# A change to a kernel

A Trainium2 kernel in raw Bass for eight cores. Each change is traced through the code before it is run; then its result is given, and at the end why.

## The inputs

From the reference program:

~~~python
kernel_name = 'mk_adj_resnorm_d1_adj_r2_6a1ece'
_drawn_inputs = setup_inputs
def setup_inputs(seed: int=0):
    np.random.seed(seed)
    _w = jnp.asarray
    def _rec_inputs():
        import jax
        import jax.numpy as jnp
        _gk = jax.random.key(seed)
        x = -9.806e-05 + 1 * jax.random.normal(jax.random.fold_in(_gk, 1), (8192, 128), jnp.float32)
        _a = jax.random.bernoulli(jax.random.fold_in(_gk, 2), 0.00195312, (8192, 8192))
        _a = jnp.logical_or(_a, jnp.eye(8192, dtype=bool))
        _af = _a.astype(jnp.float32)
        adj = _af
        return (x, adj)
    x, adj = _rec_inputs()
    def _L0_gnn_setup():
        import jax, jax.numpy as jnp
        import numpy as np
        N, F_IN, HEADS, F_OUT = (2048, 128, 4, 32)
        DENSITY = 0.05
        key = jax.random.key(seed)
        k_x, k_adj, k_w, k_as, k_ad, k_b = jax.random.split(key, 6)
        x = jax.random.normal(k_x, (N, F_IN), dtype=jnp.float32)
        adj = (jax.random.uniform(k_adj, (N, N)) < DENSITY).astype(jnp.float32)
        adj = jnp.maximum(adj, jnp.eye(N, dtype=jnp.float32))
        weight = jax.random.normal(k_w, (HEADS * F_OUT, F_IN), dtype=jnp.float32) * 0.1
        att_src = jax.random.normal(k_as, (1, HEADS, F_OUT), dtype=jnp.float32) * 0.1
        att_dst = jax.random.normal(k_ad, (1, HEADS, F_OUT), dtype=jnp.float32) * 0.1
        bias = jax.random.normal(k_b, (HEADS * F_OUT,), dtype=jnp.float32) * 0.1
        return {'x': x, 'adj_matrix': adj, 'weight': weight, 'att_src': att_src, 'att_dst': att_dst, 'bias': bias}
    _L0_gnn_all = _L0_gnn_setup()
    _L0_gnn_in = {k: v for k, v in _L0_gnn_all.items() if k in ('weight', 'att_src', 'att_dst', 'bias')}
    del _L0_gnn_all
    return {'x': x, 'adj': adj, 'L0_gnn_weight': _L0_gnn_in['weight'], 'L0_gnn_att_src': _L0_gnn_in['att_src'], 'L0_gnn_att_dst': _L0_gnn_in['att_dst'], 'L0_gnn_bias': _L0_gnn_in['bias']}
def setup_inputs(seed=0):
    import zlib
    import numpy as np
    out = dict(_drawn_inputs(seed))
    spreads = {}
    factors = {}
    for name, (base, spread) in spreads.items():
        noise = np.random.default_rng([zlib.crc32(name.encode()), seed]).standard_normal(out[name].shape)
        drawn = base * np.exp(spread * noise) if base else spread * noise
        out[name] = jnp.asarray(drawn.astype(out[name].dtype))
    for name, factor in factors.items():
        out[name] = (out[name] * factor).astype(out[name].dtype)
    return out
~~~

## The kernel

This version passes the check below. Parts that the changes do not touch are left out, as marked.

~~~python
import numpy as np
import concourse.bass as bass
from concourse import mybir
from contextlib import ExitStack
F32 = mybir.dt.float32
F16 = mybir.dt.float16
F8 = mybir.dt.float8e4
I32 = mybir.dt.int32
ALU = mybir.AluOpType
ACT = mybir.ActivationFunctionType
AX = mybir.AxisListType
CORES = 8
P = 128
UT = 2
def gat_residual_layernorm(nc, xT, x_own, adj, weights, att_cols, bias, out):
    FEAT, N = xT.shape
    OWN = x_own.shape[0]
    HEADS = 4
    PASSES = 2
    HP = HEADS // PASSES
    FO = FEAT // HEADS
    TILES = N // P
    BLKS = OWN // P
    UNITS = TILES // UT
    TOTAL = PASSES * UNITS
    VW = FO + 1
    PW = 2 * VW
    HALF = HP * PW
    RW = HP * VW
    SETS = HP + 1
    ROW = HEADS * VW
    BANK = 512
    MAXIMA = HEADS + 2
    HBANK = 4
    HBANKS = 4
    HSTEP = BANK // 2
    NMASK = 9
    EDGE = [1, 3]
    CH = 4
    CHUNKS = TILES // CH
    PART_TILES = [4, 4] + [8] * (TILES // 8 - 1) + [8] * (TILES // 8) * (PASSES - 1)
    PARTS = len(PART_TILES)
    PART_START = [sum(PART_TILES[:n]) for n in range(PARTS + 1)]
    PART_UNIT = [t // UT for t in PART_START]
    PART_OF = [max(n for n in range(PARTS) if PART_UNIT[n] <= k) for k in range(PASSES * (TILES // UT))]
    WIDE = max(PART_TILES)
    FIRST = PART_TILES[0]
    QC = FIRST * HP
    QU = UT * HP
    NF = 2
    NV = 3
    CAST_FROM = 10
    XLOADS = [512, 512, 1024, 1024, 1024, 1024, 1024, 1024, 512, 512]
    X_AHEAD = 3
    S_EARLY = 14
    DCOLS = ROW + HEADS
    SIGN_SHIFT = 3
    FLAG = 2.0 ** -5
    TOP = 2.0 ** 15
    EPS = 1e-5
    PAIRS = [(j, h) for h in range(HP) for j in range(UT)]
    DBC_AFTER = [1, 2]
    PIECE = BANK
    NEGATED_EARLY = 2
    EARLY_COMPARES = ((4, 0, 0), (5, 0, 1), (6, 1, 0), (7, 1, 1), (8, 2, 0), (9, 2, 1), (10, 3, 0), (11, 3, 1))
    EARLY_SIGNS = ((4, 0), (6, 0), (7, 1), (9, 1), (10, 2), (12, 2), (13, 3), (15, 3))
    FIRST_PACK = 13
    EARLY_UNITS = 4
    LEAD = 2
    ADJ_FIRST = 2
    X_BEFORE_ADJ = 6
    RES_BEHIND = 4
    ADJ_HALF = UNITS // 2
    WEIGHTS_AT = 10
    BIAS_AT = 26
    SUMS_AT = 1
    EARLY_SIGNED = 4
    FIRST_ENDS = 8
    ENDS_AT = 4
    WARM = 28
    WA_WARM = 8
    KEEP_WARM = 12
    GROUPS = [(0, 2), (2, 3), (5, 3)]
    SCALAR_NORMS = 2
    def vector_pairs(k):
        if k < UNITS:
            return PAIRS[:1] if k > 4 and k % 2 else PAIRS[:2]
        if k < UNITS + 5 or k >= TOTAL - 3:
            return PAIRS[:2]
        return PAIRS[:1] if k < UNITS + 14 or k % 2 else PAIRS[:2]
    def scalar_pairs(k):
        return [p for p in PAIRS if p not in vector_pairs(k)]
    ctx = ExitStack()
    with ctx:
        def sb(name, shape, dt):
            return ctx.enter_context(nc.sbuf_tensor(name, shape, dt))
        def sem(name):
            return ctx.enter_context(nc.semaphore(name))
# ... lines 99 to 101 left out
        def adj_unit(u):
            return adj_low[:, u, :, :] if u < ADJ_HALF else adj_high[:, u - ADJ_HALF, :, :]
# ... lines 104 to 106 left out
        d_bc = sb("d_bc", [P, HEADS, OWN], F32)
# ... lines 108 to 112 left out
        x_res = sb("x_res", [P, BLKS, FEAT], F32)
# ... lines 114 to 120 left out
        bias_bc = sb("bias_bc", [P, FEAT], F32)
        SC = PASSES * TILES * HP
# ... lines 123 to 139 left out
        ones = sb("ones", [MAXIMA, P], F32)
        zeros16 = sb("zeros16", [P, P], F16)
        warm = sb("warm", [P, 2], F32)
        w_in = sb("w_in", [P, 2, FEAT], F32)
        w_rhs = sb("w_rhs", [P, DCOLS], F32)
        w_heads = w_rhs[:, 0:ROW].rearrange("p (h v) -> p h v", h=HEADS)
        head_of = sb("head_of", [P, HEADS], F32)
        att_in = sb("att_in", [P, 2], F32)
        att = sb("att", [P, 2 * HEADS], F32)
        ps = ctx.enter_context(nc.psum_tensor("ps", [P, 8, BANK], F32))
        w_loaded = sem("w_loaded")
        att_loaded = sem("att_loaded")
        bias_loaded = sem("bias_loaded")
        res_loaded = sem("res_loaded")
        x_loaded = [sem(f"x_loaded{i}") for i in range(len(XLOADS))]
# ... lines 155 to 164 left out
        dbc_ready = sem("dbc_ready")
        dbc_scalar = sem("dbc_scalar")
        dbc_vector = sem("dbc_vector")
        h_ready = sem("h_ready")
        h_copied = sem("h_copied")
        s_copied = sem("s_copied")
        negated = sem("negated")
# ... lines 172 to 198 left out
        res_biased = sem("res_biased")
# ... lines 200 to 207 left out
        LAST = slice((PASSES - 1) * HP * FO, FEAT)
        def block_sums(b):
            return ps[:, b, 0:SETS * 2 * PW].rearrange("p (k c) -> p k c", k=SETS)
        def totals(own):
            return raw[:, own, HP, 0:RW].rearrange("p b (h v) -> p b h v", h=HP)
        def masked(own, k):
            return raw[:, own, 0:HP, k * VW:(k + 1) * VW]
        def weights_of(own, i):
            return (w_m[:, i * HP:(i + 1) * HP, own].rearrange("p h b -> p b h").unsqueeze(3)
                    .to_broadcast([P, own.stop - own.start, HP, VW]))
        def factors(n, t0, t1):
            return fbuf[:, n % NF, t0 * HP:t1 * HP, :, :].rearrange("p (t h) k v -> p t (h k v)", t=t1 - t0)
        block = ctx.enter_context(nc.Block())
        @block.sync
        def _(sp):
            sp.dma_start(att_in[:, :], att_cols).then_inc(att_loaded, 16)
            for i in range(len(XLOADS)):
                sp.dma_start(x_all[:, starts[i]:starts[i + 1]], xT[:, starts[i]:starts[i + 1]]).then_inc(x_loaded[i], 16)
            sp.dma_start(bias_bc[:, :], bias.partition_broadcast(P)).then_inc(bias_loaded, 16)
            sp.wait_ge(a_loaded[RES_BEHIND], 16)
            sp.dma_start(x_res[:, :, :], x_own.rearrange("(b p) f -> p b f", p=P)).then_inc(res_loaded, 16)
            out_t = out.rearrange("(b p) f -> p b f", p=P)
            scaled = 0
            for e, (b0, nb) in enumerate(GROUPS):
                if e < SCALAR_NORMS:
                    scaled += nb
                    sp.wait_ge(y_scaled, scaled)
                else:
                    sp.wait_ge(y_ready, e - SCALAR_NORMS + 1)
                sp.dma_start(out_t[:, b0:b0 + nb, :], y[:, b0:b0 + nb, :]).then_inc(out_stored, 16)
            sp.wait_ge(out_stored, 16 * len(GROUPS))
        @block.tensor
        def _(pe):
            def zero_products(n, bank):
                for _ in range(n):
                    nc.tensor.matmul(ps[:, bank, 0:P], zeros16[:, :], zeros16[:, :], start=True, stop=True)
            pe.wait_ge(zeros_ready, 1)
            zero_products(WARM, 1)
            pe.wait_ge(w_loaded, 16)
            pe.wait_ge(att_ready, 1)
            nc.tensor.matmul(ps[:, 0, 0:2 * HEADS], w_in[:, 0, :], att[:, :], start=True, stop=True).then_inc(wa_ready, 1)
            zero_products(WA_WARM, 1)
            pe.wait_ge(wa_copied, 1)
            def spread_target(i, bank):
                h, half = divmod(i, 2)
                nc.tensor.matmul(ps[:, bank, :], w_rhs[:, ROW + h:ROW + h + 1].to_broadcast([P, P]),
                                 x_all[:, half * PIECE:(half + 1) * PIECE], start=True, stop=True).then_inc(dbc_ready, 1)
            loads = 0
            for c in range(CHUNKS):
                while starts[loads] < (c + 1) * CH * P:
                    pe.wait_ge(x_loaded[loads], 16)
                    loads += 1
                if c >= HBANKS // 2:
                    pe.wait_ge(h_copied, c - HBANKS // 2 + 1)
                cols = DCOLS if c * CH < BLKS else ROW
                for j in range(CH):
                    t = c * CH + j
                    last = nc.tensor.matmul(ps[:, HBANK + (2 * c + j // 2) % HBANKS, j % 2 * HSTEP:j % 2 * HSTEP + cols],
                                            x_all[:, t * P:(t + 1) * P], w_rhs[:, 0:cols], start=True, stop=True)
                last.then_inc(h_ready, 1)
                if c in DBC_AFTER:
                    h = DBC_AFTER.index(c)
                    spread_target(2 * h, 2 - 2 * h)
                    spread_target(2 * h + 1, 3 - 2 * h)
            pe.wait_ge(dbc_scalar, 2)
            pe.wait_ge(dbc_vector, 2)
            spread_target(4, 2)
            pe.wait_ge(mx_ready, 1)
            nc.tensor.transpose(ps[0:MAXIMA, 0, 0:P], mx[:, :], ident[:, :]).then_inc(mxT_ready, 1)
            spread_target(5, 3)
            pe.wait_ge(diag_ready, 1)
            nc.tensor.matmul(ps[:, 1, 0:MAXIMA], ones[:, :], mx_diag[:, :], start=True, stop=True).then_inc(mxa_ready, 1)
            pe.wait_ge(h_copied, CHUNKS)
            spread_target(6, 6)
            spread_target(7, 7)
            zero_products(KEEP_WARM, 0)
            def open_block(i, b):
                if i:
                    pe.wait_ge(sums_out, b + 1)
                elif b == 2:
                    pe.wait_ge(dbc_scalar, 4)
                elif b == 6:
                    pe.wait_ge(dbc_vector, 3)
                elif b == 7:
                    pe.wait_ge(dbc_scalar, 5)
                nc.tensor.matmul(ps[:, b, 0:1], zeros16[:, :], zeros16[:, 0:1], start=True, stop=False, skip_group_check=True)
            def close_block(b):
                nc.tensor.matmul(ps[:, b, 0:1], zeros16[:, :], zeros16[:, 0:1],
                                 start=False, stop=True, skip_group_check=True).then_inc(sums_done, 1)
            def await_unit(k):
                if k < PART_UNIT[1]:
                    pe.wait_ge(first_lo, k + 1)
                elif k in PART_UNIT:
                    pe.wait_ge(lo_ready, PART_OF[k])
                pe.wait_ge(masks_ready, k + 1)
            def products(k, b):
                u = k % UNITS
# ... lines 305 to 333 left out
                    close_block(b)
        @block.scalar
        def _(act):
            act.dma_start(w_in[:, :, :], weights).then_inc(w_loaded, 16)
            act.wait_ge(consts_ready, 1)
            nc.scalar.activation(warm[:, 1:2], ident[:, 0:1], ACT.Exp)
            def sign(k, j, h):
                i, u = divmod(k, UNITS)
                at = (i * TILES + u * UT + j) * HP + h
                return nc.scalar.activation(mask8[:, k % NMASK, h, j, :], d_bc[:, i * HP + h, :],
                                            ACT.Sign, bias=s_all[:, at:at + 1], saturate=False)
            def copy_target(i, bank):
                h, half = divmod(i, 2)
                act.wait_ge(dbc_ready, i + 1)
                nc.scalar.copy(d_bc[:, h, half * PIECE:(half + 1) * PIECE], ps[:, bank, :]).then_inc(dbc_scalar, 1)
            turn = 0
            for c in range(CHUNKS):
                act.wait_ge(h_ready, c + 1)
                b0 = HBANK + 2 * c % HBANKS
                tiles = ps[:, b0:b0 + 2, :].rearrange("p b (t w) -> p (b t) w", t=2)
                if c * CH < BLKS:
                    nc.scalar.copy(d_col[:, :, c * CH:(c + 1) * CH].rearrange("p h t -> p t h"), tiles[:, :, ROW:DCOLS]).then_inc(dcol_copied, 1)
                nc.scalar.copy(hp[:, :, c * CH * RW:(c + 1) * CH * RW].rearrange("p s (t w) -> p t s w", t=CH),
                               tiles[:, :, 0:ROW].rearrange("p t (s w) -> p t s w", s=PASSES)).then_inc(h_copied, 1)
                if c in DBC_AFTER:
                    copy_target(2 * DBC_AFTER.index(c), 2 - 2 * DBC_AFTER.index(c))
                for at, k in EARLY_SIGNS:
                    if at == c:
                        j, h = scalar_pairs(k)[turn % 2]
                        act.wait_ge(s_copied, 2)
                        act.wait_ge(dbc_vector, h + 1)
                        act.wait_ge(dbc_scalar, h + 1)
                        last = sign(k, j, h)
                        if turn % 2:
                            last.then_inc(signs_ready, 1)
                        turn += 1
            copy_target(4, 2)
            copy_target(5, 3)
            act.wait_ge(shifted, 1)
            nc.scalar.activation(e12[:, 0:QC, 0], s_shift[:, 0:QC], ACT.Exp).then_inc(exps_ready, 1)
            nc.scalar.activation(e12[:, 0:QC, 1], s_shift[:, 0:QC], ACT.Exp, scale=0.2).then_inc(exps_ready, 1)
            def high_parts(n):
                if n >= NV:
                    act.wait_ge(units_done, PART_UNIT[n - NV + 1])
                act.wait_ge(f_ready, n)
                tiles = PART_TILES[n]
                nc.scalar.copy(vals[:, n % NV, 0, 0:tiles, :], factors(n, 0, tiles)).then_inc(hi_ready, 1)
            def signs(k):
                if k >= NMASK:
                    act.wait_ge(units_done, k - NMASK + 1)
                for j, h in scalar_pairs(k):
                    last = sign(k, j, h)
                last.then_inc(signs_ready, 1)
            def evacuate(b):
                act.wait_ge(sums_done, b + 1)
                nc.scalar.copy(raw[:, b, :, :], block_sums(b)).then_inc(sums_out, 1)
            for u in range(FIRST // UT):
                act.wait_ge(first_f, u + 1)
                nc.scalar.copy(vals[:, 0, 0, u * UT:(u + 1) * UT, :], factors(0, u * UT, (u + 1) * UT)).then_inc(first_hi, 1)
            copy_target(7, 7)
            act.wait_ge(shifted, 2)
            nc.scalar.activation(e12[:, QC:SC, 0], s_shift[:, QC:SC], ACT.Exp).then_inc(exps_ready, 1)
            nc.scalar.activation(e12[:, QC:SC, 1], s_shift[:, QC:SC], ACT.Exp, scale=0.2).then_inc(exps_ready, 1)
            high_parts(1)
            for k in range(EARLY_SIGNED, TOTAL):
                if k == UNITS:
                    act.wait_ge(dbc_vector, 3)
                signs(k)
                if k == EARLY_SIGNED:
                    high_parts(2)
                elif k + 3 in PART_UNIT[3:CAST_FROM]:
                    high_parts(PART_OF[k + 3])
                if k == WEIGHTS_AT + 1:
                    act.wait_ge(weights_shifted, 1)
                    nc.scalar.activation(w_m[:, :, :], w_m[:, :, :], ACT.Exp, scale=0.8).then_inc(weights_ready, 1)
                if k == UNITS + SUMS_AT:
                    for b in range(BLKS):
                        evacuate(b)
            def scale_group(e):
                b0, nb = GROUPS[e]
                act.wait_ge(nmean_ready, e + 1)
                for o in range(b0, b0 + nb):
                    nc.scalar.activation(y[:, o, :], y[:, o, :], ACT.Identity, bias=nmean[:, o:o + 1],
                                         scale=rstd[:, o:o + 1]).then_inc(y_scaled, 1)
# ... lines 418 to 425 left out
        def _(dve):
            steps = [0]
            def link(ins):
                steps[0] += 1
                ins.then_inc(dve_step, 1)
                dve.wait_ge(dve_step, steps[0])
            nc.vector.memset(zeros16[:, :], 0.0).then_inc(zeros_ready, 1)
            nc.vector.memset(ones[:, :], 1.0)
            nc.vector.memset(x_top[:, len(XLOADS):len(XLOADS) + 1], 1.0)
            dve.wait_ge(consts_ready, 1)
            dve.wait_ge(att_loaded, 16)
            for k in range(2):
                last = nc.vector.tensor_scalar(att[:, k * HEADS:(k + 1) * HEADS], head_of[:, :], att_in[:, k:k + 1], None, ALU.mult)
            last.then_inc(att_ready, 1)
            dve.wait_ge(w_loaded, 16)
            nc.vector.tensor_copy(w_heads[:, :, 0:FO], w_in[:, 1, :].rearrange("f (h v) -> f h v", h=HEADS))
            dve.wait_ge(wa_ready, 1)
            nc.vector.tensor_copy(w_heads[:, :, FO], ps[:, 0, 0:HEADS])
            nc.vector.tensor_copy(w_rhs[:, ROW:DCOLS], ps[:, 0, HEADS:2 * HEADS]).then_inc(wa_copied, 1)
            link(nc.vector.tensor_reduce(w_sum[:, :], w_in[:, 0, :], axis=AX.X, op=ALU.add, apply_absolute_value=True))
            nc.vector.tensor_scalar(mx[:, HEADS + 1:MAXIMA], w_sum[:, :], 1.0, None, ALU.max)
            s_tiles = s_all[:, :].rearrange("p (s t h) -> p s t h", s=PASSES, h=HP)
            s_in_hp = hq[:, :, FO].rearrange("p (s t h) -> p s t h", s=PASSES, h=HP)
            def largest_s(t0, t1, to):
                return nc.vector.tensor_reduce(s_part[:, :, to].rearrange("p (s h) -> p s h", s=PASSES),
                                               s_in_hp[:, :, t0:t1, :].rearrange("p s t h -> p s h t"), axis=AX.X, op=ALU.max)
# ... lines 452 to 458 left out
            def pack_unit(k):
                if k < UNITS:
                    dve.wait_ge(a_loaded[k], 16)
                dve.wait_ge(compared, k + 1)
                dve.wait_ge(signs_ready, k + 1)
                flags = mask_words[:, k % NMASK, :, :]
                adj_words = adj_unit(k % UNITS).rearrange("p j m -> p (j m)").bitcast(I32)
                nc.vector.scalar_tensor_tensor(flags, flags, SIGN_SHIFT,
                                               adj_words.unsqueeze(1).to_broadcast([P, HP, UT * OWN // 4]),
                                               ALU.logical_shift_right, ALU.bitwise_and).then_inc(masks_ready, 1)
            def negate_s(t0, t1, i):
                at = slice((i * TILES + t0) * HP, (i * TILES + t1) * HP)
                return nc.vector.tensor_scalar(neg_s[:, at], s_all[:, at], -1.0, None, ALU.mult)
            loads = 0
            for c in range(CHUNKS):
                while loads < len(XLOADS) and starts[loads] < min((c + X_AHEAD) * CH * P, N):
                    dve.wait_ge(x_loaded[loads], 16)
                    nc.vector.tensor_reduce(x_top[:, loads:loads + 1], x_all[:, starts[loads]:starts[loads + 1]], axis=AX.X,
                                            op=ALU.max, apply_absolute_value=True).then_inc(reduced, 1)
                    loads += 1
                dve.wait_ge(h_copied, c + 1)
                if c == CHUNKS - 1:
                    largest_s(S_EARLY * CH, TILES, 1).then_inc(reduced, 1)
                nc.vector.tensor_copy(s_tiles[:, :, c * CH:(c + 1) * CH, :], s_in_hp[:, :, c * CH:(c + 1) * CH, :]).then_inc(s_copied, 1)
                if c in DBC_AFTER:
                    h = DBC_AFTER.index(c)
                    dve.wait_ge(dbc_ready, 2 * h + 2)
                    nc.vector.tensor_copy(d_bc[:, h, PIECE:OWN], ps[:, 3 - 2 * h, :]).then_inc(dbc_vector, 1)
                if c == S_EARLY - 1:
                    largest_s(0, S_EARLY * CH, 0).then_inc(reduced, 1)
                if c == NEGATED_EARLY:
                    dve.wait_ge(s_copied, EARLY_UNITS * UT // CH)
                    negate_s(0, EARLY_UNITS * UT, 0).then_inc(negated, 1)
                for at, k, pair in EARLY_COMPARES:
                    if at == c:
                        dve.wait_ge(negated, 1)
                        j, h = vector_pairs(k)[pair]
                        dve.wait_ge(dbc_scalar, h + 1)
                        dve.wait_ge(dbc_vector, h + 1)
                        last = compare(k, [(j, h)])
                        if pair == len(vector_pairs(k)) - 1:
# ... lines 500 to 502 left out
                if c == CHUNKS - 2:
                    dve.wait_ge(reduced, len(XLOADS) + 1)
                    nc.vector.tensor_reduce(mx[:, HEADS:HEADS + 1], x_top[:, :], axis=AX.X, op=ALU.max)
            dve.wait_ge(reduced, len(XLOADS) + 2)
            nc.vector.tensor_reduce(mx[:, 0:HEADS], s_part[:, :, :], axis=AX.X, op=ALU.max).then_inc(mx_ready, 1)
            dve.wait_ge(s_copied, CHUNKS)
            negate_s(EARLY_UNITS * UT, TILES, 0)
            negate_s(0, TILES, 1).then_inc(negated, 1)
            dve.wait_ge(mxT_ready, 1)
            dve.wait_ge(scale_ready, 1)
# ... lines 513 to 515 left out
            def shift(maxima, t0, t1, passes):
                return nc.vector.tensor_tensor(
                    s_shift[:, :].rearrange("p (s t h) -> p s t h", s=PASSES, h=HP)[:, passes, t0:t1, :], s_tiles[:, passes, t0:t1, :],
                    maxima.rearrange("p (s h) -> p s h", s=PASSES)[:, passes, :].unsqueeze(2)
                    .to_broadcast([P, passes.stop - passes.start, t1 - t0, HP]), ALU.subtract)
            shift(ps[:, 1, 0:HEADS], 0, CH, slice(0, 1)).then_inc(shifted, 1)
            link(nc.vector.tensor_copy(mxa[:, :], ps[:, 1, 0:MAXIMA]))
            link(nc.vector.tensor_tensor(bound[:, :], mxa[:, HEADS:HEADS + 1], mxa[:, HEADS + 1:MAXIMA], ALU.mult))
# ... lines 524 to 532 left out
            def first_low_parts(u):
                tiles = slice(u * UT, (u + 1) * UT)
                dve.wait_ge(first_hi, u + 1)
                nc.vector.tensor_tensor(vals[:, 0, 1, tiles, :], factors(0, u * UT, (u + 1) * UT),
                                        vals[:, 0, 0, tiles, :], ALU.subtract).then_inc(first_lo, 1)
            first_low_parts(0)
            shift(mxa[:, 0:HEADS], CH, TILES, slice(0, 1))
            shift(mxa[:, 0:HEADS], 0, TILES, slice(1, PASSES)).then_inc(shifted, 1)
            first_low_parts(1)
            dve.wait_ge(dbc_ready, 7)
            nc.vector.tensor_copy(d_bc[:, 3, 0:PIECE], ps[:, 6, :]).then_inc(dbc_vector, 1)
            def low_parts(n):
                if n < CAST_FROM:
                    dve.wait_ge(hi_ready, n)
                else:
                    dve.wait_ge(hi_cast, 16 * (n - CAST_FROM + 1))
                tiles = PART_TILES[n]
                nc.vector.tensor_tensor(vals[:, n % NV, 1, 0:tiles, :], factors(n, 0, tiles),
                                        vals[:, n % NV, 0, 0:tiles, :], ALU.subtract).then_inc(lo_ready, 1)
            def product(n):
                if n == NF:
                    dve.wait_ge(first_lo, FIRST // UT)
                elif n > NF:
                    dve.wait_ge(lo_ready, n - NF)
                q = slice(PART_START[n] * HP, PART_START[n + 1] * HP)
                shape = [P, q.stop - q.start, 2, VW]
                nc.vector.tensor_tensor(fbuf[:, n % NF, 0:shape[1], :, :], hq[:, q, :].unsqueeze(2).to_broadcast(shape),
                                        e12[:, q, :].unsqueeze(3).to_broadcast(shape), ALU.mult).then_inc(f_ready, 1)
            def compare_unit(k):
                if k >= TOTAL:
                    return
                if k >= NMASK:
                    dve.wait_ge(units_done, k - NMASK + 1)
                if k == UNITS:
                    dve.wait_ge(dbc_scalar, 5)
                    dve.wait_ge(dbc_vector, 3)
                compare(k, vector_pairs(k)).then_inc(compared, 1)
            everything = slice(0, BLKS)
            first = y[:, :, 0:HP * FO].rearrange("p b (h v) -> p b h v", h=HP)
            def end_first_pass(at):
# ... lines 573 to 592 left out
                    dve.wait_ge(first_end, 5)
                    last = nc.vector.tensor_tensor(first, total[:, :, :, 0:FO], rden[:, :, :].unsqueeze(3).to_broadcast([P, BLKS, HP, FO]), ALU.mult)
                elif at == 6:
                    dve.wait_ge(res_biased, 1)
                    dve.wait_ge(first_end, 6)
                    last = nc.vector.tensor_tensor(y[:, :, 0:HP * FO], y[:, :, 0:HP * FO], x_res[:, :, 0:HP * FO], ALU.add)
                else:
# ... lines 600 to 604 left out
            nc.vector.tensor_scalar(e12[:, QC:SC, :], e12[:, QC:SC, :], hscale[:, :], None, ALU.mult).then_inc(exps_scaled, 1)
            dve.wait_ge(exps_scaled, 1)
            product(1)
            dve.wait_ge(negated, 2)
            pack_unit(1)
            low_parts(1)
            product(2)
            for k in range(2, TOTAL):
                compare_unit(k + LEAD)
                if k == WEIGHTS_AT:
                    dve.wait_ge(dcol_copied, BLKS // CH)
                    nc.vector.tensor_tensor(w_m[:, :, :], d_col[:, :, :], mxa[:, 0:HEADS].unsqueeze(2).to_broadcast([P, HEADS, BLKS]),
                                            ALU.add).then_inc(weights_shifted, 1)
                if k == BIAS_AT:
                    dve.wait_ge(bias_loaded, 16)
                    dve.wait_ge(res_loaded, 16)
                    nc.vector.tensor_tensor(x_res[:, :, :], x_res[:, :, :], bias_bc[:, :].unsqueeze(1).to_broadcast([P, BLKS, FEAT]),
                                            ALU.add).then_inc(res_biased, 1)
                if k + 1 in PART_UNIT[2:PARTS]:
                    n = PART_OF[k + 1]
                    low_parts(n)
# ... lines 626 to 632 left out
            def step(e, ins):
                done[0] += 1
                done_of[e] = done[0]
                ins.then_inc(final_step, 1)
            def after_step(e):
                dve.wait_ge(final_step, done_of[e])
            def own_of(e):
                b0, nb = GROUPS[e]
                return slice(b0, b0 + nb)
            def add_parts(e):
                own = own_of(e)
                dve.wait_ge(low_out, own.stop)
                sums = ps[:, own, 0:SETS * 2 * PW].rearrange("p b (k c) -> p b k c", k=SETS)
                step(e, nc.vector.tensor_tensor(raw[:, own, :, 0:PW], sums[:, :, :, 0:PW], raw[:, own, :, PW:2 * PW], ALU.add))
# ... lines 647 to 653 left out
            def weigh(e):
                own = own_of(e)
                after_step(e)
                step(e, nc.vector.tensor_tensor(totals(own), totals(own), weights_of(own, PASSES - 1), ALU.mult))
            def add_masked(e):
                own = own_of(e)
                after_step(e)
                step(e, nc.vector.tensor_tensor(totals(own), totals(own), masked(own, 1), ALU.add))
            def invert(e):
                own = own_of(e)
                after_step(e)
                step(e, nc.vector.reciprocal(rden[:, own, :], totals(own)[:, :, :, FO]))
# ... lines 666 to 670 left out
            def residual(e):
                own = own_of(e)
                after_step(e)
                step(e, nc.vector.tensor_tensor(y[:, own, LAST], y[:, own, LAST], x_res[:, own, LAST], ALU.add))
# ... lines 675 to 686 left out
            def add_eps(e):
                own = own_of(e)
                after_step(e)
                nc.vector.tensor_scalar(rstd[:, own], mv[:, own, 1], EPS, None, ALU.add).then_inc(var_ready, 1)
            def negate_mean(e):
                own = own_of(e)
                dve.wait_ge(rstd_ready, e + 1)
                nc.vector.scalar_tensor_tensor(nmean[:, own], mv[:, own, 0], -1.0, rstd[:, own], ALU.mult, ALU.mult).then_inc(nmean_ready, 1)
# ... lines 695 to 713 left out
        def _(pool):
            nc.gpsimd.memset(ident[:, :], 0.0)
            nc.gpsimd.memset(head_of[:, :], 1.0).then_inc(pool_const, 1)
            pool.wait_ge(pool_const, 1)
            nc.gpsimd.affine_select(out=ident[:, :], in_=ident[:, :], compare_op=ALU.not_equal, fill=1.0, base=0,
                                    pattern=[[-1, P]], channel_multiplier=1)
            nc.gpsimd.affine_select(out=head_of[:, :], in_=head_of[:, :], compare_op=ALU.is_ge, fill=0.0, base=0,
                                    pattern=[[-FO, HEADS]], channel_multiplier=1).then_inc(pool_const, 1)
            pool.wait_ge(pool_const, 2)
            nc.gpsimd.affine_select(out=head_of[:, :], in_=head_of[:, :], compare_op=ALU.is_ge, fill=0.0, base=FO - 1,
                                    pattern=[[FO, HEADS]], channel_multiplier=-1).then_inc(consts_ready, 1)
            nc.gpsimd.tensor_copy(mx_scale[:, :], ident[0:MAXIMA, 0:MAXIMA]).then_inc(pool_const, 1)
            pool.wait_ge(pool_const, 3)
            nc.gpsimd.tensor_scalar(mx_scale[:, HEADS:HEADS + 1], mx_scale[:, HEADS:HEADS + 1], 1.0 / TOP, None, ALU.mult).then_inc(scale_ready, 1)
            nc.gpsimd.memset(halfpow[:, :], -0.5).then_inc(half_ready, 1)
            def load(u):
                pool.dma_start(adj_unit(u), adj[u]).then_inc(a_loaded[u], 16)
            pool.wait_ge(x_loaded[X_BEFORE_ADJ], 16)
            for u in range(ADJ_FIRST):
                load(u)
            pool.wait_ge(x_loaded[len(XLOADS) - 1], 16)
            for u in range(ADJ_FIRST, ADJ_HALF):
                load(u)
            pool.wait_ge(s_copied, CHUNKS)
            nc.gpsimd.memset(hq[:, :, FO], 1.0).then_inc(ones_set, 1)
            pool.wait_ge(reduced, len(XLOADS))
            pool.wait_ge(h_ready, CHUNKS)
            pool.wait_ge(dbc_ready, 2 * HEADS)
            for u in range(ADJ_HALF, UNITS):
                load(u)
            for n in range(CAST_FROM, PARTS):
                pool.wait_ge(f_ready, n)
                pool.wait_ge(units_done, PART_UNIT[n - NV + 1])
                tiles = PART_TILES[n]
                pool.dma_start(vals[:, n % NV, 0, 0:tiles, :], factors(n, 0, tiles)).then_inc(hi_cast, 16)
            pool.wait_ge(half_ready, 1)
            for e, (b0, nb) in enumerate(GROUPS):
                pool.wait_ge(var_ready, e + 1)
                nc.gpsimd.tensor_tensor(rstd[:, b0:b0 + nb], rstd[:, b0:b0 + nb], halfpow[:, b0:b0 + nb], ALU.pow).then_inc(rstd_ready, 1)
_ORDER = ["xT", "x_own", "adj", "weights", "att", "bias"]
def kernel(x, adj, L0_gnn_weight, L0_gnn_att_src, L0_gnn_att_dst, L0_gnn_bias):
    import concourse.bacc as bacc
    from concourse.bass_utils import run_bass_kernel_spmd
    x, adj, weight = np.asarray(x), np.asarray(adj), np.asarray(L0_gnn_weight)
    n, feat = x.shape
    own = n // CORES
    common = {
        "weights": np.ascontiguousarray(np.stack([weight, weight.T], axis=1)),
        "att": np.ascontiguousarray(np.stack([np.asarray(L0_gnn_att_src).reshape(feat),
                                              np.asarray(L0_gnn_att_dst).reshape(feat)], axis=1)),
        "bias": np.ascontiguousarray(np.asarray(L0_gnn_bias)),
    }
    maps = []
    for c in range(CORES):
        mine = slice(c * own, (c + 1) * own)
        order = (np.arange(n) + c * own) % n
        a = adj[order, mine].reshape(n // (UT * P), UT, P, own).transpose(0, 2, 1, 3)
        maps.append(dict(common, xT=np.ascontiguousarray(x[order].T), x_own=np.ascontiguousarray(x[mine]),
                         adj=np.ascontiguousarray(a)))
    nc = bacc.Bacc("TRN2", target_bir_lowering=False, num_devices=1)
    args = [nc.dram_tensor(f"in_{name}", maps[0][name].shape, mybir.dt.from_np(maps[0][name].dtype), kind="ExternalInput").ap()
            for name in _ORDER]
    args.append(nc.dram_tensor("out", (own, feat), F32, kind="ExternalOutput").ap())
    gat_residual_layernorm(nc, *args)
    r = run_bass_kernel_spmd(nc, [{f"in_{name}": a for name, a in m.items()} for m in maps], core_ids=list(range(CORES)))
    return np.concatenate([r.results[c]["out"] for c in range(CORES)], axis=0)
~~~

## The check

Each version is built for the chip and then run in the instruction-level simulator with its race detector on. The run must end, and the outputs must be finite and agree with the reference within bounds. A version can fail by a data race, a semaphore race, a deadlock, NaN or inf, wrong values, a read of memory that it has not written, or a refusal by the build. The simulator fills memory that was never written with NaN and refuses most reads of bytes that still belong to an earlier tile. The race detector takes semaphore waits and drains, with what follows from them, as order. Queue order serves between TensorE's matmuls and transposes, except in the row-tile case below; on another engine it does not order a compute instruction's write after an earlier compute instruction's read, whatever the distance. It also counts as data races, when nothing orders them, two engines on one PSUM bank and 32-partition quadrant, reads included; two matmuls from different row tiles of one tiling mode into one bank and quadrant; and two Pool instructions in which different Q7 cores both read or both write the same 16 partitions, the cores being counted from each operand's start partition. A wait on an engine's compute instruction covers its earlier compute instructions. Most reads of SBUF or PSUM bytes last written under another tensor's name are refused, padding included.

## Change 1, to the kernel above

~~~diff
--- before.py
+++ after.py
@@ -12,7 +12,7 @@
 CORES = 8
 P = 128
 UT = 2
-def gat_residual_layernorm(nc, xT, x_own, adj, weights, att_cols, bias, out):
+def gat_residual_layernorm(nc, xT, x_own, adj, weights, bias, out):
     FEAT, N = xT.shape
     OWN = x_own.shape[0]
     HEADS = 4
@@ -59,22 +59,23 @@
     TOP = 2.0 ** 15
     EPS = 1e-5
     PAIRS = [(j, h) for h in range(HP) for j in range(UT)]
-    DBC_AFTER = [1, 2]
+    DBC_AFTER = [-1, 1]
     PIECE = BANK
-    NEGATED_EARLY = 2
-    EARLY_COMPARES = ((4, 0, 0), (5, 0, 1), (6, 1, 0), (7, 1, 1), (8, 2, 0), (9, 2, 1), (10, 3, 0), (11, 3, 1))
-    EARLY_SIGNS = ((4, 0), (6, 0), (7, 1), (9, 1), (10, 2), (12, 2), (13, 3), (15, 3))
+    S_CHUNKS = 2
+    S_COPIES = [2, 4, 6, 14, 16]
+    NEGATED_AT = [2, 4, 6]
+    EARLY_COMPARES = ((2, 0, 0), (3, 0, 1), (4, 1, 0), (5, 1, 1), (6, 2, 0), (7, 2, 1), (8, 3, 0), (9, 3, 1), (10, 4, 0), (11, 4, 1), (12, 5, 0), (13, 5, 1))
+    EARLY_SIGNS = ((2, 0), (3, 0), (5, 1), (6, 1), (7, 2), (8, 2), (9, 3), (11, 3), (12, 4), (13, 4), (14, 5), (15, 5))
     FIRST_PACK = 13
-    EARLY_UNITS = 4
+    EARLY_UNITS = 6
     LEAD = 2
     ADJ_FIRST = 2
     X_BEFORE_ADJ = 6
-    RES_BEHIND = 4
+    RES_BEHIND = 29
     ADJ_HALF = UNITS // 2
     WEIGHTS_AT = 10
-    BIAS_AT = 26
+    BIAS_BEHIND = 11
     SUMS_AT = 1
-    EARLY_SIGNED = 4
     FIRST_ENDS = 8
     ENDS_AT = 4
     WARM = 28
@@ -84,7 +85,7 @@
     SCALAR_NORMS = 2
     def vector_pairs(k):
         if k < UNITS:
-            return PAIRS[:1] if k > 4 and k % 2 else PAIRS[:2]
+            return PAIRS[:1] if k >= EARLY_UNITS and k % 2 else PAIRS[:2]
         if k < UNITS + 5 or k >= TOTAL - 3:
             return PAIRS[:2]
         return PAIRS[:1] if k < UNITS + 14 or k % 2 else PAIRS[:2]
@@ -140,15 +141,15 @@
         ones = sb("ones", [MAXIMA, P], F32)
         zeros16 = sb("zeros16", [P, P], F16)
         warm = sb("warm", [P, 2], F32)
-        w_in = sb("w_in", [P, 2, FEAT], F32)
+        w_att = sb("w_att", [P, 2 * FEAT + 2], F32)
+        w_in = w_att[:, 0:2 * FEAT].rearrange("p (k f) -> p k f", k=2)
+        att_in = w_att[:, 2 * FEAT:2 * FEAT + 2]
         w_rhs = sb("w_rhs", [P, DCOLS], F32)
         w_heads = w_rhs[:, 0:ROW].rearrange("p (h v) -> p h v", h=HEADS)
         head_of = sb("head_of", [P, HEADS], F32)
-        att_in = sb("att_in", [P, 2], F32)
         att = sb("att", [P, 2 * HEADS], F32)
         ps = ctx.enter_context(nc.psum_tensor("ps", [P, 8, BANK], F32))
         w_loaded = sem("w_loaded")
-        att_loaded = sem("att_loaded")
         bias_loaded = sem("bias_loaded")
         res_loaded = sem("res_loaded")
         x_loaded = [sem(f"x_loaded{i}") for i in range(len(XLOADS))]
@@ -220,7 +221,6 @@
         block = ctx.enter_context(nc.Block())
         @block.sync
         def _(sp):
-            sp.dma_start(att_in[:, :], att_cols).then_inc(att_loaded, 16)
             for i in range(len(XLOADS)):
                 sp.dma_start(x_all[:, starts[i]:starts[i + 1]], xT[:, starts[i]:starts[i + 1]]).then_inc(x_loaded[i], 16)
             sp.dma_start(bias_bc[:, :], bias.partition_broadcast(P)).then_inc(bias_loaded, 16)
@@ -253,6 +253,10 @@
                 nc.tensor.matmul(ps[:, bank, :], w_rhs[:, ROW + h:ROW + h + 1].to_broadcast([P, P]),
                                  x_all[:, half * PIECE:(half + 1) * PIECE], start=True, stop=True).then_inc(dbc_ready, 1)
             loads = 0
+            while starts[loads] < 2 * PIECE:
+                pe.wait_ge(x_loaded[loads], 16)
+                spread_target(loads, 2 + loads)
+                loads += 1
             for c in range(CHUNKS):
                 while starts[loads] < (c + 1) * CH * P:
                     pe.wait_ge(x_loaded[loads], 16)
@@ -334,7 +338,7 @@
                     close_block(b)
         @block.scalar
         def _(act):
-            act.dma_start(w_in[:, :, :], weights).then_inc(w_loaded, 16)
+            act.dma_start(w_att[:, :], weights).then_inc(w_loaded, 16)
             act.wait_ge(consts_ready, 1)
             nc.scalar.activation(warm[:, 1:2], ident[:, 0:1], ACT.Exp)
             def sign(k, j, h):
@@ -346,7 +350,8 @@
                 h, half = divmod(i, 2)
                 act.wait_ge(dbc_ready, i + 1)
                 nc.scalar.copy(d_bc[:, h, half * PIECE:(half + 1) * PIECE], ps[:, bank, :]).then_inc(dbc_scalar, 1)
-            turn = 0
+            copy_target(0, 2)
+            turn = [0] * TOTAL
             for c in range(CHUNKS):
                 act.wait_ge(h_ready, c + 1)
                 b0 = HBANK + 2 * c % HBANKS
@@ -359,14 +364,14 @@
                     copy_target(2 * DBC_AFTER.index(c), 2 - 2 * DBC_AFTER.index(c))
                 for at, k in EARLY_SIGNS:
                     if at == c:
-                        j, h = scalar_pairs(k)[turn % 2]
-                        act.wait_ge(s_copied, 2)
+                        j, h = scalar_pairs(k)[turn[k]]
+                        turn[k] += 1
+                        act.wait_ge(s_copied, k * UT // CH // S_CHUNKS + 1)
                         act.wait_ge(dbc_vector, h + 1)
                         act.wait_ge(dbc_scalar, h + 1)
                         last = sign(k, j, h)
-                        if turn % 2:
+                        if turn[k] == len(scalar_pairs(k)):
                             last.then_inc(signs_ready, 1)
-                        turn += 1
             copy_target(4, 2)
             copy_target(5, 3)
             act.wait_ge(shifted, 1)
@@ -395,11 +400,11 @@
             nc.scalar.activation(e12[:, QC:SC, 0], s_shift[:, QC:SC], ACT.Exp).then_inc(exps_ready, 1)
             nc.scalar.activation(e12[:, QC:SC, 1], s_shift[:, QC:SC], ACT.Exp, scale=0.2).then_inc(exps_ready, 1)
             high_parts(1)
-            for k in range(EARLY_SIGNED, TOTAL):
+            for k in range(EARLY_UNITS, TOTAL):
                 if k == UNITS:
                     act.wait_ge(dbc_vector, 3)
                 signs(k)
-                if k == EARLY_SIGNED:
+                if k == EARLY_UNITS:
                     high_parts(2)
                 elif k + 3 in PART_UNIT[3:CAST_FROM]:
                     high_parts(PART_OF[k + 3])
@@ -433,11 +438,10 @@
             nc.vector.memset(ones[:, :], 1.0)
             nc.vector.memset(x_top[:, len(XLOADS):len(XLOADS) + 1], 1.0)
             dve.wait_ge(consts_ready, 1)
-            dve.wait_ge(att_loaded, 16)
+            dve.wait_ge(w_loaded, 16)
             for k in range(2):
                 last = nc.vector.tensor_scalar(att[:, k * HEADS:(k + 1) * HEADS], head_of[:, :], att_in[:, k:k + 1], None, ALU.mult)
             last.then_inc(att_ready, 1)
-            dve.wait_ge(w_loaded, 16)
             nc.vector.tensor_copy(w_heads[:, :, 0:FO], w_in[:, 1, :].rearrange("f (h v) -> f h v", h=HEADS))
             dve.wait_ge(wa_ready, 1)
             nc.vector.tensor_copy(w_heads[:, :, FO], ps[:, 0, 0:HEADS])
@@ -466,9 +470,14 @@
                 nc.vector.scalar_tensor_tensor(flags, flags, SIGN_SHIFT,
                                                adj_words.unsqueeze(1).to_broadcast([P, HP, UT * OWN // 4]),
                                                ALU.logical_shift_right, ALU.bitwise_and).then_inc(masks_ready, 1)
+            def copy_s(n):
+                chunks = slice((0 if n == 0 else S_COPIES[n - 1]) * CH, S_COPIES[n] * CH)
+                return nc.vector.tensor_copy(s_tiles[:, :, chunks, :], s_in_hp[:, :, chunks, :]).then_inc(s_copied, 1)
             def negate_s(t0, t1, i):
                 at = slice((i * TILES + t0) * HP, (i * TILES + t1) * HP)
                 return nc.vector.tensor_scalar(neg_s[:, at], s_all[:, at], -1.0, None, ALU.mult)
+            dve.wait_ge(dbc_ready, 2)
+            nc.vector.tensor_copy(d_bc[:, 0, PIECE:OWN], ps[:, 3, :]).then_inc(dbc_vector, 1)
             loads = 0
             for c in range(CHUNKS):
                 while loads < len(XLOADS) and starts[loads] < min((c + X_AHEAD) * CH * P, N):
@@ -479,19 +488,21 @@
                 dve.wait_ge(h_copied, c + 1)
                 if c == CHUNKS - 1:
                     largest_s(S_EARLY * CH, TILES, 1).then_inc(reduced, 1)
-                nc.vector.tensor_copy(s_tiles[:, :, c * CH:(c + 1) * CH, :], s_in_hp[:, :, c * CH:(c + 1) * CH, :]).then_inc(s_copied, 1)
+                if c + 1 in S_COPIES:
+                    copy_s(S_COPIES.index(c + 1))
                 if c in DBC_AFTER:
                     h = DBC_AFTER.index(c)
                     dve.wait_ge(dbc_ready, 2 * h + 2)
                     nc.vector.tensor_copy(d_bc[:, h, PIECE:OWN], ps[:, 3 - 2 * h, :]).then_inc(dbc_vector, 1)
                 if c == S_EARLY - 1:
                     largest_s(0, S_EARLY * CH, 0).then_inc(reduced, 1)
-                if c == NEGATED_EARLY:
-                    dve.wait_ge(s_copied, EARLY_UNITS * UT // CH)
-                    negate_s(0, EARLY_UNITS * UT, 0).then_inc(negated, 1)
+                if c + 1 in NEGATED_AT:
+                    n = NEGATED_AT.index(c + 1)
+                    dve.wait_ge(s_copied, n + 1)
+                    negate_s(0 if n == 0 else S_COPIES[n - 1] * CH, S_COPIES[n] * CH, 0).then_inc(negated, 1)
                 for at, k, pair in EARLY_COMPARES:
                     if at == c:
-                        dve.wait_ge(negated, 1)
+                        dve.wait_ge(negated, k * UT // CH // S_CHUNKS + 1)
                         j, h = vector_pairs(k)[pair]
                         dve.wait_ge(dbc_scalar, h + 1)
                         dve.wait_ge(dbc_vector, h + 1)
@@ -505,8 +516,8 @@
                     nc.vector.tensor_reduce(mx[:, HEADS:HEADS + 1], x_top[:, :], axis=AX.X, op=ALU.max)
             dve.wait_ge(reduced, len(XLOADS) + 2)
             nc.vector.tensor_reduce(mx[:, 0:HEADS], s_part[:, :, :], axis=AX.X, op=ALU.max).then_inc(mx_ready, 1)
-            dve.wait_ge(s_copied, CHUNKS)
-            negate_s(EARLY_UNITS * UT, TILES, 0)
+            dve.wait_ge(s_copied, len(S_COPIES))
+            negate_s(S_COPIES[len(NEGATED_AT) - 1] * CH, TILES, 0)
             negate_s(0, TILES, 1).then_inc(negated, 1)
             dve.wait_ge(mxT_ready, 1)
             dve.wait_ge(scale_ready, 1)
@@ -559,7 +570,7 @@
                 nc.vector.tensor_tensor(fbuf[:, n % NF, 0:shape[1], :, :], hq[:, q, :].unsqueeze(2).to_broadcast(shape),
                                         e12[:, q, :].unsqueeze(3).to_broadcast(shape), ALU.mult).then_inc(f_ready, 1)
             def compare_unit(k):
-                if k >= TOTAL:
+                if k < EARLY_UNITS or k >= TOTAL:
                     return
                 if k >= NMASK:
                     dve.wait_ge(units_done, k - NMASK + 1)
@@ -593,7 +604,7 @@
                     dve.wait_ge(first_end, 5)
                     last = nc.vector.tensor_tensor(first, total[:, :, :, 0:FO], rden[:, :, :].unsqueeze(3).to_broadcast([P, BLKS, HP, FO]), ALU.mult)
                 elif at == 6:
-                    dve.wait_ge(res_biased, 1)
+                    dve.wait_ge(res_biased, 16)
                     dve.wait_ge(first_end, 6)
                     last = nc.vector.tensor_tensor(y[:, :, 0:HP * FO], y[:, :, 0:HP * FO], x_res[:, :, 0:HP * FO], ALU.add)
                 else:
@@ -605,7 +616,7 @@
             nc.vector.tensor_scalar(e12[:, QC:SC, :], e12[:, QC:SC, :], hscale[:, :], None, ALU.mult).then_inc(exps_scaled, 1)
             dve.wait_ge(exps_scaled, 1)
             product(1)
-            dve.wait_ge(negated, 2)
+            dve.wait_ge(negated, len(NEGATED_AT) + 1)
             pack_unit(1)
             low_parts(1)
             product(2)
@@ -615,11 +626,6 @@
                     dve.wait_ge(dcol_copied, BLKS // CH)
                     nc.vector.tensor_tensor(w_m[:, :, :], d_col[:, :, :], mxa[:, 0:HEADS].unsqueeze(2).to_broadcast([P, HEADS, BLKS]),
                                             ALU.add).then_inc(weights_shifted, 1)
-                if k == BIAS_AT:
-                    dve.wait_ge(bias_loaded, 16)
-                    dve.wait_ge(res_loaded, 16)
-                    nc.vector.tensor_tensor(x_res[:, :, :], x_res[:, :, :], bias_bc[:, :].unsqueeze(1).to_broadcast([P, BLKS, FEAT]),
-                                            ALU.add).then_inc(res_biased, 1)
                 if k + 1 in PART_UNIT[2:PARTS]:
                     n = PART_OF[k + 1]
                     low_parts(n)
@@ -734,7 +740,7 @@
             pool.wait_ge(x_loaded[len(XLOADS) - 1], 16)
             for u in range(ADJ_FIRST, ADJ_HALF):
                 load(u)
-            pool.wait_ge(s_copied, CHUNKS)
+            pool.wait_ge(s_copied, len(S_COPIES))
             nc.gpsimd.memset(hq[:, :, FO], 1.0).then_inc(ones_set, 1)
             pool.wait_ge(reduced, len(XLOADS))
             pool.wait_ge(h_ready, CHUNKS)
@@ -746,11 +752,16 @@
                 pool.wait_ge(units_done, PART_UNIT[n - NV + 1])
                 tiles = PART_TILES[n]
                 pool.dma_start(vals[:, n % NV, 0, 0:tiles, :], factors(n, 0, tiles)).then_inc(hi_cast, 16)
+                if n == BIAS_BEHIND:
+                    pool.wait_ge(bias_loaded, 16)
+                    pool.wait_ge(res_loaded, 16)
+                    pool.dma_start(x_res[:, :, :], bias_bc[:, :].unsqueeze(1).to_broadcast([P, BLKS, FEAT]),
+                                   accum_op=ALU.add).then_inc(res_biased, 16)
             pool.wait_ge(half_ready, 1)
             for e, (b0, nb) in enumerate(GROUPS):
                 pool.wait_ge(var_ready, e + 1)
                 nc.gpsimd.tensor_tensor(rstd[:, b0:b0 + nb], rstd[:, b0:b0 + nb], halfpow[:, b0:b0 + nb], ALU.pow).then_inc(rstd_ready, 1)
-_ORDER = ["xT", "x_own", "adj", "weights", "att", "bias"]
+_ORDER = ["xT", "x_own", "adj", "weights", "bias"]
 def kernel(x, adj, L0_gnn_weight, L0_gnn_att_src, L0_gnn_att_dst, L0_gnn_bias):
     import concourse.bacc as bacc
     from concourse.bass_utils import run_bass_kernel_spmd
@@ -758,9 +769,8 @@
     n, feat = x.shape
     own = n // CORES
     common = {
-        "weights": np.ascontiguousarray(np.stack([weight, weight.T], axis=1)),
-        "att": np.ascontiguousarray(np.stack([np.asarray(L0_gnn_att_src).reshape(feat),
-                                              np.asarray(L0_gnn_att_dst).reshape(feat)], axis=1)),
+        "weights": np.ascontiguousarray(np.concatenate([weight, weight.T, np.asarray(L0_gnn_att_src).reshape(feat, 1),
+                                                        np.asarray(L0_gnn_att_dst).reshape(feat, 1)], axis=1)),
         "bias": np.ascontiguousarray(np.asarray(L0_gnn_bias)),
     }
     maps = []
~~~

### Trace

**Step 1. The diff in order.**
- The `att_cols` parameter goes.
- `DBC_AFTER` becomes `[-1, 1]`. `S_CHUNKS`, `S_COPIES`, `NEGATED_AT` and new `EARLY_COMPARES`/`EARLY_SIGNS` arrive. `EARLY_UNITS` goes 4 to 6, `RES_BEHIND` 4 to 29, and `BIAS_AT` becomes `BIAS_BEHIND` 11. `EARLY_SIGNED` (4) goes.
- `vector_pairs` uses `k >= EARLY_UNITS`.
- `w_att` [P, 258] holds `w_in` and `att_in` as views, and `att_loaded` goes.
- SP loses one DMA.
- PE spreads targets 0 and 1 (banks 2, 3) before the chunk loop.
- ACT loads `w_att`, runs `copy_target(0, 2)` first, uses a per-unit `turn`, and starts its main loop at `EARLY_UNITS`.
- DVE waits `w_loaded` earlier, gets `copy_s`, copies `d_bc[:, 0, PIECE:]` before the loop, and negates in three pieces inside the loop. `compare_unit` skips k < 6.
- The `res_biased` wait becomes 16, and the DVE bias add goes.
- Pool waits `s_copied` 5 and issues an accumulating DMA into `x_res`.
- The host concatenates weights and attention columns.

**Step 2. Are the merged weights sound?** The host array is [128, 128+128+1+1] = [128, 258], and `w_att` is `2 * FEAT + 2` = 258 wide. The view `w_in[:, 0, :]` is weight and `w_in[:, 1, :]` is its transpose, as before. Columns 256 and 257 are `att_in`. DVE reads them after `dve.wait_ge(w_loaded, 16)`, and PE keeps its own `w_loaded` wait. The removed `att_loaded` wait is thereby replaced.

**Step 3. Can the early spreads overwrite something or read too early?** PE has passed `wa_copied` 1, so `w_rhs[:, ROW:DCOLS]` is written. `starts` is 0, 512, 1024, ..., so the while loop takes loads 0 and 1. Each trip waits for its own half of the first 1024 columns and writes bank 2, then bank 3. ACT reads bank 2 after `dbc_ready` 1, and DVE reads bank 3 after `dbc_ready` 2. At c = 1, h = 1, so targets 2 and 3 go to banks 0 and 1. Bank 0 was last read by DVE before `wa_copied`, and bank 1 held only warm-up products. ACT takes target 2 from bank 0 and DVE takes target 3 from bank 1. `spread_target(4, 2)` waits `dbc_scalar` 2 and `dbc_vector` 2, which covers all four reads. `loads` = 2 at c = 0 is right, because chunks 0 and 1 need only columns below 1024 and c = 2 waits `x_loaded[2]`.

**Step 4. Do the coarser s copies cover the early units?** `copy_s(0)` at c = 1 copies tiles 0..7, `copy_s(1)` at c = 3 tiles 8..15, `copy_s(2)` at c = 5 tiles 16..23, `copy_s(3)` at c = 13 tiles 24..55, and `copy_s(4)` at c = 15 tiles 56..63. The wait `k * UT // CH // S_CHUNKS + 1` gives 1 for k = 0..3 (tiles 0..7) and 2 for k = 4, 5 (tiles 8..11). The negations use the same pieces: 0..7, 8..15, 16..23, then 24..63 after the loop. `negated` reaches 3, then 4, matching `len(NEGATED_AT) + 1`. Every tile is covered.

**Step 5. Do the early signs and compares count correctly?** For k < 6 both engines have two pairs. `EARLY_SIGNS` names each of k = 0..5 twice, in order, so `signs_ready` reaches 6. ACT's first sign at c = 2 needs `s_copied` 1 and `dbc_vector` 2, both produced by DVE at c = 1 from `h_copied` 2 and `dbc_ready` 4. No cycle arises there. `EARLY_COMPARES` also names k = 0..5 twice. The increment of `compared` and the first pack are partly left out. Slots k % 9 are 0..5, so none is reused early.

**Step 6. Does `compare_unit` resume at the right unit?** At k = 2 and 3 it is called with 4 and 5 and returns. At k = 4 it handles unit 6. The sequence has no gap.

**Step 7. Does the later start of ACT's main loop drop anything besides signs?** The loop is now `for k in range(EARLY_UNITS, TOTAL)`, so k = 6 is first; it was 4. The body also calls `high_parts`:
- `if k == EARLY_UNITS: high_parts(2)`
- `elif k + 3 in PART_UNIT[3:CAST_FROM]: high_parts(PART_OF[k + 3])`

`PART_TILES` is 4, 4, then fifteen 8s. `PART_START` is 0, 4, 8, 16, 24, 32, ..., and `PART_UNIT` is 0, 2, 4, 8, 12, 16, 20, 24, 28, 32, .... The slice `[3:10]` is 8, 12, 16, 20, 24, 28, 32, so the calls fall at k = 5, 9, 13, 17, 21, 25, 29. Before, k = 5 was inside the loop and called `high_parts(3)`. Now k = 5 does not exist. At k = 6, `high_parts(2)` is called, and k = 9 calls `high_parts(4)`. Does another printed line call part 3? Only `high_parts(1)` stands outside the loop. `high_parts(3)` is lost.

**Step 8. What waits on it?** DVE's `low_parts(n)` has `dve.wait_ge(hi_ready, n)` for n < 10. At k = 3, `low_parts(2)` needs `hi_ready` 2, supplied by parts 1 and 2. At k = 7, k + 1 = 8 gives n = 3, and `low_parts(3)` needs `hi_ready` 3. The next increment comes from `high_parts(4)`, which first executes `act.wait_ge(f_ready, 4)`. The line issuing `product(4)` is left out. If it follows `low_parts(3)`, as the printed `low_parts(1)`, `product(2)` pair suggests, ACT and DVE wait on each other for ever at this point.

**Step 9. Does the result depend on the unseen placement?** Suppose `product(4)` comes earlier. The increments of `hi_ready` are then from parts 1, 2, 4, 5, 6, 7, 8, 9, which is eight in total. `low_parts(9)`, reached at k = 31, waits for 9. Parts 10 and up increment `hi_cast`, not `hi_ready`. That wait can never be met, so the hang is certain either way.

**Step 10. Remaining places.** Pool's `s_copied` 5 precedes the `hq` ones memset and covers DVE's earlier `largest_s` reads. The accumulating DMA is issued from GpSimd, the queue the Trainium skill's DMA page requires for accumulation. It follows the full increments of `bias_loaded` and `res_loaded`, and its readers wait for 16. It stands behind n = 11, whose `f_ready` wait is not reached once DVE has stopped. SP's wait on `a_loaded[29]` is met, since the Pool loads need only early semaphores.

**Step 11. Weighing.** The early section is consistent in banks, counts and coverage. The one fault found is the lost `high_parts(3)`. It starves `hi_ready` on every schedule, most likely at unit 7 and at the latest at unit 31. The forecast is a deadlock between ACT and DVE, with PE and Pool stalled behind them.

Verdict before the run: it deadlocks (chance of passing: 2 in 100).

### Result

The version deadlocked.

~~~text
DeadlockException: Deadlock detected!
simulate(): machine quiescent with 54 timeline(s) still parked — deadlock:
  core 0 I-3551: parked on SemWait { wait: SyncWait { sync_type: semaphore, id: 176, ant_name: Some("f_ready"), wait_mode: sem_ge_imm, wait_value: Some(4), wait_reg: None }, receive_overhead_ns: 8 }
  core 0 I-3999: parked on SemWait { wait: SyncWait { sync_type: semaphore, id: 177, ant_name: Some("hi_ready"), wait_mode: sem_ge_imm, wait_value: Some(3), wait_reg: None }, receive_overhead_ns: 7 }
[cut]
~~~

## Trying a fix

Steps 7 and 8 found this fault. The message, cut after two lines, parks ACT on `f_ready` 4 inside `high_parts(4)` and DVE on `hi_ready` 3 inside `low_parts(3)`. A repair must issue `high_parts(3)` between parts 2 and 4; unit 7 is the first free place.

~~~diff
--- before.py
+++ after.py
@@ -407,4 +407,6 @@
                 if k == EARLY_UNITS:
                     high_parts(2)
+                elif k == EARLY_UNITS + 1:
+                    high_parts(3)
                 elif k + 3 in PART_UNIT[3:CAST_FROM]:
                     high_parts(PART_OF[k + 3])
~~~

Part 3 again precedes part 4, so `hi_ready` counts parts 1 to 9 in order. At unit 7 ACT waits for `units_done` 2 and `f_ready` 3; the latter likely follows `low_parts(2)`, which part 2 at unit 6 releases. Unit 7 is not one of the other `high_parts` units, so no call is displaced. The remaining risk is a fault later in the run, such as in the accumulating DMA into `x_res`, that the deadlock hid; its waits look complete. Chance of passing: 89 in 100.

The patched version passed the check.

The run confirms that part 3, put back at unit 7, ends the deadlock, and that no other fault stood behind it in the check; the patched version was not run on a chip. It cures the fault, adds no order beyond part 3's own waits and keeps all six early units. "Unit 7 is the first free place" is too strong: unit 6, behind part 2, looks open too, though that was not run. The place of `product(3)` was guessed, since its line is left out.

## Why change 1 failed

The rule comes from the code: `low_parts(n)` waits for `hi_ready` n for n < `CAST_FROM`, so ACT must execute each `high_parts(n)` from part 1 to part 9, in order. In the passing kernel `EARLY_SIGNED` = 4 protected the same `elif`, because k = 5 was in the loop.

A chip would hang too: the waits are real instructions, and the Trainium skill's page on debugging hangs names an unsatisfiable set of semaphore waits as a cause. Not run.

The trace in hindsight. Steps 7 and 9, which decide the verdict, hold, and so does step 8 but for one word. Step 8 says that `high_parts(4)` first waits for `f_ready` 4; since 4 >= `NV`, its wait for `units_done` 4 stands before that, and it was met, as the parked wait shows. Step 8 guessed the place of the left-out `product(4)`; the two parked waits settle that it had not completed when `low_parts(3)` waited, so the stop is at k = 7. Step 9 made the verdict independent of that guess: eight increments against nine asked for. Step 5 left the increment of `compared` open, since its lines are left out. The trace named no second fault, and the patched version, which restores part 3 alone, showed none.

To carry over. When a change moves the start of a loop whose body also triggers other work at particular indices, list every index that triggers something and check that each still falls inside the range, then compare the increments that remain with the largest value waited for.
